# A change to a kernel

A Trainium2 kernel in raw Bass for eight cores. Each change is traced through the code before it is run; then its result is given, and at the end why.

## The inputs

From the reference program:

~~~python
kernel_name = 'mk_seq_postln_d1_jaxref_1024_d17573'
def setup_inputs(seed: int = 0):
    np.random.seed(seed)
    _w = jnp.asarray
    def _L0_attn_setup():
        import math
        import jax, jax.numpy as jnp
        import numpy as np
        DIM = 1024
        HID = 2048
        QKD = 128
        GSZ = 256
        NUM_BUCKETS = 32
        MAX_DIST = 128
        def _rel_pos_bias(rel_emb):
            pos = jnp.arange(GSZ)
            n = -(pos[None, :] - pos[:, None])
            nb = NUM_BUCKETS // 2
            ret = (n < 0).astype(jnp.int32) * nb
            n = jnp.abs(n)
            max_exact = nb // 2
            is_small = n < max_exact
            val_large = max_exact + (jnp.log(jnp.maximum(n, 1).astype(jnp.float32) / max_exact) / math.log(MAX_DIST / max_exact) * (nb - max_exact)).astype(jnp.int32)
            val_large = jnp.minimum(val_large, nb - 1)
            bucket = ret + jnp.where(is_small, n, val_large)
            return rel_emb[bucket, 0] * QKD ** 0.5
        key = jax.random.key(seed)
        ks = jax.random.split(key, 10)
        return {'x': jax.random.normal(ks[0], (4, 4096, DIM), dtype=jnp.float32), 'norm_g': jnp.ones((DIM,), jnp.float32), 'norm_b': jnp.zeros((DIM,), jnp.float32), 'W_h': 0.02 * jax.random.normal(ks[1], (DIM, HID * 2), jnp.float32), 'b_h': jnp.zeros((HID * 2,), jnp.float32), 'W_qk': 0.02 * jax.random.normal(ks[2], (DIM, QKD), jnp.float32), 'b_qk': jnp.zeros((QKD,), jnp.float32), 'qk_gamma': 1.0 + 0.02 * jax.random.normal(ks[3], (4, QKD), jnp.float32), 'qk_beta': jnp.zeros((4, QKD), jnp.float32), 'rel_emb': 0.02 * jax.random.normal(ks[4], (NUM_BUCKETS, 1), jnp.float32), 'W_o': 0.02 * jax.random.normal(ks[5], (HID, DIM), jnp.float32), 'b_o': jnp.zeros((DIM,), jnp.float32)}
    _L0_attn_in = _L0_attn_setup()
    def _L0_ffn_setup():
        import jax, jax.numpy as jnp
        import numpy as np
        HIDDEN = 1024
        INTER = 4096
        key = jax.random.key(seed)
        k1, k2, k3, k4, k5 = jax.random.split(key, 5)
        hidden_states = jax.random.normal(k1, (4, 2048, HIDDEN), dtype=jnp.float32)
        W1 = jax.random.normal(k2, (HIDDEN, INTER), dtype=jnp.float32) * (1.0 / np.sqrt(HIDDEN))
        b1 = jax.random.normal(k3, (INTER,), dtype=jnp.float32) * 0.02
        W2 = jax.random.normal(k4, (INTER, HIDDEN), dtype=jnp.float32) * (1.0 / np.sqrt(INTER))
        b2 = jax.random.normal(k5, (HIDDEN,), dtype=jnp.float32) * 0.02
        return {'hidden_states': hidden_states, 'W1': W1, 'b1': b1, 'W2': W2, 'b2': b2}
    _L0_ffn_in = _L0_ffn_setup()
    _d = {
        "L0_attn_x": _L0_attn_in["x"],
        "L0_attn_norm_g": _L0_attn_in["norm_g"],
        "L0_attn_norm_b": _L0_attn_in["norm_b"],
        "L0_attn_W_h": _L0_attn_in["W_h"],
        "L0_attn_b_h": _L0_attn_in["b_h"],
        "L0_attn_W_qk": _L0_attn_in["W_qk"],
        "L0_attn_b_qk": _L0_attn_in["b_qk"],
        "L0_attn_qk_gamma": _L0_attn_in["qk_gamma"],
        "L0_attn_qk_beta": _L0_attn_in["qk_beta"],
        "L0_attn_rel_emb": _L0_attn_in["rel_emb"],
        "L0_attn_W_o": _L0_attn_in["W_o"],
        "L0_attn_b_o": _L0_attn_in["b_o"],
        "L0_ffn_W1": _L0_ffn_in["W1"],
        "L0_ffn_b1": _L0_ffn_in["b1"],
        "L0_ffn_W2": _L0_ffn_in["W2"],
        "L0_ffn_b2": _L0_ffn_in["b2"],
    }
    _x0 = _d["L0_attn_x"]
    _d["L0_attn_x"] = jax.random.normal(jax.random.fold_in(jax.random.key(seed), 1), (8, 4096, 1024), dtype=_x0.dtype)
    del _x0
    return _d
~~~

## The kernel

This version passes the check below. Parts that the changes do not touch are left out, as marked.

~~~python
import numpy as np
import ml_dtypes
import concourse.bass as bass
import concourse.mybir as mybir
from concourse.bass_utils import run_bass_kernel_spmd
F32 = mybir.dt.float32
BF16 = mybir.dt.bfloat16
AF = mybir.ActivationFunctionType
ALU = mybir.AluOpType
DM = 1024
HID = 2048
QKD = 128
# ... lines 13 to 18 left out
NB = 8
# ... lines 20 to 29 left out
def unit_at(t, s):
    if t >= 8:
        return 4 * t + s
    return t // 4 * 8 + s * 4 + t % 4 if s < 2 else s * 8 + t
# ... lines 34 to 43 left out
def block_at(slot_of, u):
    for b in range(NB):
# ... lines 46 to 48 left out
def build_program():
    nc = bass.Bass("TRN2", target_bir_lowering=False, dynamic_dma_scratch_size=4096)
# ... lines 51 to 68 left out
    nf_sp = dtmp("nf_sp", [NB, 128, 4096], BF16)
    v_sp = dtmp("v_sp", [NT, 128, HID], BF16)
    hd_sp = dtmp("hd_sp", [NB, 128, 1536], BF16)
# ... lines 72 to 107 left out
    gated = at("gated", o, 16 * 512, BF16)
    gsum = at("gsum", o + 16384, 3 * 1024, BF16)
# ... lines 110 to 127 left out
    w1_at = wg_at + [o + 65536 + 7168 * k for k in range(3)] + [wo_at + 7168 * k for k in range(4)] + [o]
    w1 = [at(f"w1s{k}", w1_at[k], 3584, BF16) for k in range(16)]
    xs = [at("xs0", o + 32768, 7 * 2048, BF16), at("xs1", o + 87040, 7 * 2048, BF16)]
    h1st = at("h1st", o + 8192, 2 * 4096, BF16)
    snp = at("snp", o + 24576, 512, F32)
    snu3 = at("snu3", o + 26624, 512, F32)
    snu2 = at("snu2", o + 28672, 2 * 512, F32)
    b2 = at("b2s", o + 61440, 1024, F32)
    w2_at = [o + 32768 + 7168 * k for k in range(4)] + w1_at[:12]
    w2 = [at(f"w2s{k}", w2_at[k], 3584, BF16) for k in range(16)]
    g0_at = [o + 115712, o + 119808, o + 123904, wo_at + 28672, 68608, 72704, 76800]
    hg = [[at(f"hg0{q}", g0_at[q], 2048, BF16) for q in range(7)],
          [at(f"hg1{q}", o + 87040 + 4096 * q, 2048, BF16) for q in range(7)]]
    x3_at = [80896, 84992, o, o + 4096] + [o + 8192 + 4096 * k for k in range(4)]
    x3 = [at(f"x3{k}", x3_at[k], 1024, F32) for k in range(8)]
    pb = []
    for i in range(8):
        pb.append(nc.alloc_psum_tensor(f"pb{i}", [128, 512], F32))
    pT = pb[6][:, 0:256].bitcast(BF16)
    pT7 = pb[7][:, 0:256].bitcast(BF16)
    def sem(name):
        return nc.alloc_semaphore(name)
    def sems(name, n):
        return [nc.alloc_semaphore(f"{name}{i}") for i in range(n)]
    d_prm, d_id, d_wqk, d_row = (sem(n) for n in ("d_prm", "d_id", "d_wqk", "d_row"))
    d_x = sems("d_x", XR)
    d_wv = sems("d_wv", 2)
    d_bv = sems("d_bv", 2)
    d_wgo = sems("d_wgo", 4)
    d_nf = sems("d_nf", 4)
    d_nfb = sem("d_nfb")
    d_vst = sems("d_vst", 3)
    d_hst = sems("d_hst", 2)
    d_hr = sems("d_hr", 2)
    d_v = sem("d_v")
    d_xr = sems("d_xr", 4)
    d_x2o = sems("d_x2o", 4)
    d_x2bo = sems("d_x2bo", 2)
    d_wc = sems("d_wc", 8)
    d_w12 = sems("d_w12", 8)
    d_xs = sems("d_xs", 4)
    d_h1o = sems("d_h1o", 2)
    d_hg = sems("d_hg", 2)
    d_x2r = sems("d_x2r", 4)
    d_out = sems("d_out", 4)
# ... lines 173 to 179 stand in the diff
    def ring(t, n):
        return t % n, t // n
    def wt(eng, s, v):
        if v > 0:
            eng.wait_ge(S[s] if isinstance(s, str) else s, v)
    def bn_stats(ve, src, k):
        c = (k % 4) * 12
        wt(ve, "s_mv", k - 3)
        ve.bn_stats(bnst[:, c:c + 6], src[:, 0:512]).then_inc(S["s_bn"], 1)
        ve.bn_stats(bnst[:, c + 6:c + 12], src[:, 512:1024]).then_inc(S["s_bn"], 1)
        ve.wait_ge(S["s_bn"], 2 * k + 2)
        wt(ve, "s_nm", k - 7)
        m = (k % 8) * 2
        ve.bn_aggr(mv[:, m:m + 2], bnst[:, c:c + 12]).then_inc(S["s_mv"], 1)
    def rs_chain(gp, k):
        j, m = k % 8, (k % 8) * 2
        gp.wait_ge(S["s_mv"], k + 1)
        if k >= NT + 8:
            wt(gp, "s_x2f", min(k - NT - 7, NT))
            wt(gp, "s_no3", k - 2 * NT - 7)
        gp.tensor_scalar(veps[:, j:j + 1], mv[:, m + 1:m + 2], EPS, None, ALU.add).then_inc(S["s_ve"], 1)
        gp.wait_ge(S["s_ve"], k + 1)
        gp.tensor_tensor(rstd[:, j:j + 1], veps[:, j:j + 1], mhalf[:], ALU.pow).then_inc(S["s_rs"], 1)
        gp.wait_ge(S["s_rs"], k + 1)
        gp.tensor_scalar(nmr[:, j:j + 1], mv[:, m:m + 1], rstd[:, j:j + 1], -1.0, ALU.mult, ALU.mult).then_inc(S["s_nm"], 1)
    def tile3(g, j):
        return 8 * (g // 4) + 4 * j + g % 4
    def nfm_tok(t, c):
        b, i = divmod(t, 4)
        o_ = b % 4 * 4096 + c * 512 + i * 128
        return nfr[:, o_:o_ + 128]
    def nfr_free(eng, t):
        if t >= 16 and t % 4 == 0:
            b = t // 4 - 4
            eng.wait_ge(S["s_vmm"], unit_at(4 * b + 3, 3) + 1)
            eng.wait_ge(d_nf[b % 4], 16)
    def wo_q(k, q):
# ... lines 217 to 222 stand in the diff
    def emit_sync(sy):
        def load_bv(s):
            if s >= 2:
                sy.wait_ge(d_bv[s % 2], 16)
            sy.dma_start(out=bv[:, s * 512:(s + 1) * 512],
                         in_=bass.AP(bv_h.tensor, s * 512, [[0, 128], [1, 512]])).then_inc(d_bv[s % 2], 16)
        def load_x(t):
            i, n = ring(t, XR)
            wt(sy, "s_n0", t - 2 if t < 8 else t - XR + 1)
            sy.dma_start(out=xt[:, i * 1024:(i + 1) * 1024], in_=x_h[t * 128:(t + 1) * 128, :]).then_inc(d_x[i], 16)
        def store_nf(b):
            sy.wait_ge(S["s_nfa"], 4 * b + 4)
            sy.wait_ge(S["s_nfd"], 4 * b + 4)
            i = b % 4
            sy.dma_start(out=nf_sp[b, :, :], in_=nfr[:, i * 4096:(i + 1) * 4096]).then_inc(d_nf[i], 16)
        def store_v(q):
            i, n = ring(q, 3)
            sy.wait_ge(S["s_vsi"], 4 * q + 4)
            src = vst[:, i * 2048:(i + 1) * 2048]
            if q < 8:
                t0, s = unit(4 * q)
                dst = bass.AP(v_sp.tensor, t0 * 128 * HID + s * 512, [[HID, 128], [128 * HID, 4], [1, 512]])
            else:
                dst = v_sp[q, :, :]
            sy.dma_start(out=dst, in_=src).then_inc(d_vst[i], 16)
        def store_h(b):
            i, n = ring(b, 2)
            sy.wait_ge(S["s_hd"], b + 1)
            sy.dma_start(out=hd_sp[b, :, :], in_=hst[:, i * 1536:(i + 1) * 1536]).then_inc(d_hst[i], 16)
        def load_nfb(b):
            sy.wait_ge(d_nf[b % 4], 16 * (b // 4 + 1))
            sy.dma_start(out=nfb[:], in_=nf_sp[b, :, :]).then_inc(d_nfb, 16)
        def load_heads(b):
            i, n = ring(b, 2)
            wt(sy, d_hst[i], 16 * (b // 2 + 1))
            sy.dma_start(out=hring[i][:], in_=hd_sp[b, :, :]).then_inc(d_hr[i], 16)
        def load_v(t):
            i = t % 4
            sy.dma_start(out=vb[:, i * 2048:(i + 1) * 2048], in_=v_sp[t, :, :]).then_inc(d_v, 16)
        for t in range(3):
            load_x(t)
        for u in range(0, NU + 6):
            for t in range(3, NT):
                if t_slot(t - 5 if t >= 5 else 0) == u:
# ... lines 267 to 273 left out
            for b in range(NB):
# ... lines 275 to 278 left out
            if u == 119:
                sy.wait_ge(S["s_T"], NT)
                load_heads(0)
                sy.wait_ge(S["s_vmm"], unit_at(19, 3) + 1)
                wt(sy, d_nf[0], 32)
# ... lines 284 to 288 left out
        sy.wait_ge(S["s_vmm"], NU)
        sy.wait_ge(S["s_vad"], NU)
        sy.wait_ge(S["s_lkv"], NU)
        sy.wait_ge(S["s_hd"], NB)
        sy.wait_ge(S["s_lkT"], NB)
# ... lines 294 to 300 left out
        def store_x2(t):
            i = t % 4
            sy.wait_ge(S["s_x2bf"], t + 1)
            sy.dma_start(out=x2b_sp[t * 128:(t + 1) * 128, :],
                         in_=x2bf[:, t % 2 * 1024:(t % 2 + 1) * 1024]).then_inc(d_x2bo[t % 2], 16)
            sy.wait_ge(S["s_x2f"], t + 1)
            sy.dma_start(out=x2_sp[t * 128:(t + 1) * 128, :], in_=xr[:, i * 1024:(i + 1) * 1024]).then_inc(d_x2o[i], 16)
        def load_xs(p, q):
# ... lines 309 to 312 left out
            dst = bass.AP(xs[p % 2], q * 2048, [[7 * 2048, 128], [512, 4], [1, 512]])
# ... lines 314 to 320 left out
        sy.dma_start(out=bo[:], in_=bass.AP(bo_h.tensor, 0, [[0, 128], [1, 1024]])).then_inc(d_row, 16)
        sy.wait_ge(d_nf[3], 32)
# ... lines 323 to 325 left out
        for b in range(NB):
# ... lines 327 to 332 left out
            sy.wait_ge(S["s_gp3"], 8 * b + 8)
            if b + 1 < NB:
                sy.wait_ge(S["s_nfs"], 4 * b + 4)
                load_nfb(b + 1)
                sy.wait_ge(S["s_q"], 16 * b + 16)
                for t in range(4 * b + 4, 4 * b + 8):
                    load_v(t)
                if b + 2 < NB:
                    load_heads(b + 2)
            else:
# ... lines 343 to 345 left out
                sy.wait_ge(S["s_god"], 8 * NB)
                sy.wait_ge(S["s_gev"], 8 * NB)
# ... lines 348 to 351 left out
            if b + 1 < NB:
                load_xr(4 * b + 4)
            store_x2(4 * b + 1)
            if b + 1 < NB:
                load_xr(4 * b + 5)
        sy.wait_ge(S["s_wo"], 14 * NB)
# ... lines 358 to 362 left out
        sy.dma_start(out=b2[:], in_=bass.AP(b2_h.tensor, 0, [[0, 128], [1, 1024]])).then_inc(d_row, 16)
        def store_h1(r):
# ... lines 365 to 368 left out
            dst = bass.AP(h1_sp.tensor, 4 * p * 4 * 262144 + j * 256, [[2048, 128], [262144, 16], [1, 256]])
            sy.dma_start(out=dst, in_=bass.AP(h1st, i * 4096, [[8192, 128], [256, 16], [1, 256]])).then_inc(d_h1o[i], 16)
# ... lines 371 to 433 left out
    def emit_gpsimd(gp):
# ... lines 435 to 441 left out
        def norm0(t):
# ... lines 443 to 448 left out
            gp.tensor_scalar(n0[:, (t % 2) * 1024:(t % 2 + 1) * 1024], xt[:, i * 1024:(i + 1) * 1024],
                             rstd[:, j:j + 1], nmr[:, j:j + 1], ALU.mult, ALU.add).then_inc(S["s_n0"], 1)
        def heads(b):
            i, n = ring(b, 2)
            gp.wait_ge(S["s_qks"], b + 1)
            gp.wait_ge(S["s_init"], 1)
            wt(gp, "s_lkT", b)
            gp.tensor_scalar(lkfm[:], qkf[:], gs[:, 3:4], bs[:, 3:4], ALU.mult, ALU.add).then_inc(S["s_lk"], 1)
            if n:
                wt(gp, d_hst[i], 16 * n)
            for k, h in ((0, 0), (1, 2)):
                gp.tensor_scalar(hst[:, i * 1536 + k * 512:i * 1536 + (k + 1) * 512], qkf[:],
                                 gs[:, h:h + 1], bs[:, h:h + 1], ALU.mult, ALU.add)
            gp.tensor_scalar(hst[:, i * 1536 + 1024:i * 1536 + 1536], qkf[:],
                             gs[:, 1:2], bs[:, 1:2], ALU.mult, ALU.add).then_inc(S["s_hd"], 1)
        def sums_left(w, n, sem_, k):
            q = lambda i: w[:, 512 * i:512 * i + 512]
            if k == 0:
                gp.tensor_tensor(q(4), q(3), q(2), ALU.add).then_inc(sem_, 1)
            elif k == 1:
                gp.wait_ge(sem_, 4 * n + 1)
                gp.tensor_tensor(q(3), q(0), q(3), ALU.subtract).then_inc(sem_, 1)
            elif k == 2:
                gp.tensor_tensor(q(5), q(4), q(0), ALU.subtract).then_inc(sem_, 1)
            else:
                gp.wait_ge(sem_, 4 * n + 3)
                gp.tensor_tensor(q(6), q(1), q(5), ALU.subtract).then_inc(sem_, 1)
        for t in range(NT):
            norm0(t)
            if t == 0:
                gp.dma_start(out=wqk[:], in_=wqk_h[:, :]).then_inc(d_wqk, 16)
            if t in (1, 4, 6):
                load_wv((1, 4, 6).index(t) + 1)
            if t % 4 == 1 and t >= 5:
                heads(t // 4 - 1)
            if 8 <= t < 16:
                wt(gp, d_wgo[t % 4], 16 * ((t - 8) // 4))
                gp.dma_start(out=wgs[t - 8][:, 0:2048], in_=wg_h[t - 8, :, :]).then_inc(d_wgo[t % 4], 16)
            if 17 <= t < 25:
                k = t - 17
                gp.wait_ge(d_wgo[k % 4], 16 * (k // 4 + 2))
                gp.dma_start(out=wos[k][:], in_=wo_h[k, :, :]).then_inc(d_wgo[k % 4], 16)
            if 12 <= t < 28:
                n, h = divmod(t - 12, 2)
                gp.wait_ge(d_wgo[n % 4], 16 * (n // 4 + 1))
                for k in (2 * h, 2 * h + 1):
                    sums_left(wgs[n], n, S["s_wgs"], k)
        heads(7)
# ... lines 497 to 518 stand in the diff
            gp.wait_ge(d_hst[i], 64)
            gp.wait_ge(d_nf[2 + i], 32)
        for k in range(6):
            gp.wait_ge(d_wgo[k % 4], 16 * (k // 4 + 3))
            gp.tensor_tensor(wo_q(k, 4), wo_q(k, 3), wo_q(k, 0), ALU.subtract).then_inc(S["s_wotp"], 1)
            gp.wait_ge(S["s_wotp"], 4 * k + 1)
            gp.tensor_tensor(wo_q(k, 5), wo_q(k, 2), wo_q(k, 4), ALU.subtract).then_inc(S["s_wotp"], 1)
            gp.tensor_tensor(wo_q(k, 3), wo_q(k, 2), wo_q(k, 3), ALU.subtract).then_inc(S["s_wotp"], 1)
            gp.wait_ge(S["s_wotp"], 4 * k + 3)
            gp.tensor_tensor(wo_q(k, 6), wo_q(k, 1), wo_q(k, 5), ALU.subtract).then_inc(S["s_wotp"], 1)
        def sums_w1(k):
            gp.wait_ge(d_w12[k % 8], 16 * (k // 8 + 1))
            for i in range(4):
                sums_left(w1[k], k, S["s_w1s"], i)
        def sums_w2(k):
            q = lambda i: w2[k][:, 512 * i:512 * i + 512]
            gp.wait_ge(d_w12[k % 8], 16 * (k // 8 + 3))
            gp.tensor_tensor(q(4), q(3), q(0), ALU.subtract).then_inc(S["s_w2s"], 1)
            gp.wait_ge(S["s_w2s"], 4 * k + 1)
            gp.tensor_tensor(q(3), q(2), q(3), ALU.subtract).then_inc(S["s_w2s"], 1)
            gp.tensor_tensor(q(5), q(2), q(4), ALU.subtract).then_inc(S["s_w2s"], 1)
            gp.wait_ge(S["s_w2s"], 4 * k + 3)
            gp.tensor_tensor(q(6), q(1), q(5), ALU.subtract).then_inc(S["s_w2s"], 1)
        def x_plus(t):
            i, n = ring(t, 4)
            if t == 0:
                gp.wait_ge(d_row, 32)
                gp.tensor_scalar(bo[:], bo[:], 0.5, None, ALU.mult).then_inc(S["s_initp"], 1)
                gp.wait_ge(S["s_initp"], 2)
            gp.wait_ge(d_xr[i], 16 * (n + 1))
            gp.tensor_tensor(xr[:, i * 1024:(i + 1) * 1024], xr[:, i * 1024:(i + 1) * 1024], bo[:],
                             ALU.add).then_inc(S["s_xb"], 1)
        def x2(t):
            i, k = t % 4, (NT + t) % 8
            v = xr[:, i * 1024:(i + 1) * 1024]
            rs_chain(gp, NT + t)
            gp.wait_ge(S["s_nm"], NT + t + 1)
            wt(gp, d_x2bo[t % 2], 16 * (t // 2))
            if t == 0:
                gp.wait_ge(d_vst[1], 16 * 11)
                gp.wait_ge(d_vst[2], 16 * 10)
            gp.tensor_scalar(x2bf[:, t % 2 * 1024:(t % 2 + 1) * 1024], v, rstd[:, k:k + 1], nmr[:, k:k + 1],
                             ALU.mult, ALU.add).then_inc(S["s_x2bf"], 1)
            gp.wait_ge(S["s_x2bf"], t + 1)
            gp.tensor_scalar(v, v, rstd[:, k:k + 1], nmr[:, k:k + 1], ALU.mult, ALU.add).then_inc(S["s_x2f"], 1)
        def cast_w(k):
            src, dst = (w1_h, w1_sp) if k < 16 else (w2_h, w2_sp)
            wt(gp, d_wc[k % 8], 16 * (k // 8))
            gp.dma_start(out=dst[k % 16, :, :], in_=src[k % 16, :, :]).then_inc(d_wc[k % 8], 16)
        for b in range(NB):
            for t in range(4 * b, 4 * b + 4):
                if t < 28:
# ... lines 571 to 577 stand in the diff
            sums_w1(k)
            if k:
                x2(27 + k)
        for k in range(5, 16):
            sums_w1(k)
        for k in range(12, 16):
            gp.wait_ge(S["s_p3"], 4 * k - 30)
            cast_w(16 + k)
        for k in range(16):
            sums_w2(k)
        def add_b2(g):
            gp.wait_ge(d_x2r[g % 4], 32 * (g // 4 + 1))
            for j in range(2):
                i = (2 * g + j) % 8
                gp.tensor_tensor(x3[i][:], x3[i][:], b2[:], ALU.add).then_inc(S["s_b2"], 1)
        gp.wait_ge(d_row, 48)
        add_b2(0)
        for g in range(16):
            if g + 1 < 16:
                add_b2(g + 1)
            for j in range(2):
                rs_chain(gp, 2 * NT + 2 * g + j)
    def emit_tensor(te):
        def transposes(t):
            te.wait_ge(S["s_n0"], t + 1)
            if t == 0:
                te.wait_ge(d_id, 16)
            wt(te, "s_nfa", t)
            wt(te, "s_nfd", t)
            j = (t % 2) * 1024
            for c in range(8):
                dst = pT[:, c * 128:(c + 1) * 128] if c < 4 else pT7[:, (c - 4) * 128:(c - 3) * 128]
                mm = te.transpose(dst, n0[:, j + c * 128:j + (c + 1) * 128], ident[:])
            mm.then_inc(S["s_T"], 1)
        def qk(b):
            te.wait_ge(d_wqk, 16)
            n = 1 + max(t for t in range(NT) if t_slot(t) <= qk_slot(b))
            wt(te, "s_nfa", n)
            wt(te, "s_nfd", n)
            for c in range(8):
                o_ = b % 4 * 4096 + c * 512
                mm = te.matmul(pb[7][:], wqk[:, c * 128:(c + 1) * 128], nfr[:, o_:o_ + 512],
                               start=(c == 0), stop=(c == 7))
            mm.then_inc(S["s_qk"], 1)
        def lk_transpose(b):
# ... lines 623 to 626 left out
        def v_unit(u):
# ... lines 628 to 637 left out
            mm.then_inc(S["s_vmm"], 1)
# ... lines 639 to 646 left out
        def sim(k):
            b, g = divmod(k, 2)
            wt(te, d_hr[b % 2], 16 * (b // 2 + 1))
            if k == 0:
                te.wait_ge(S["s_qks"], NB)
                te.wait_ge(S["s_nfd"], NT)
            wt(te, "s_sma", k)
# ... lines 654 to 660 left out
            mm.then_inc(S["s_sim"], 1)
        for u in range(NU):
            for t in tiles_at(u):
                for b in range(NB):
# ... lines 665 to 689 left out
        def prodg(bank, n, qa, qb, first, last_):
            for c in range(4):
                w_ = qa * 512 + c * 128
                mm = te.matmul(bank[:, 0:256], wgs[n][:, w_:w_ + 128], g_rhs(c, qb),
                               start=(first and c == 0), stop=(last_ and c == 3), skip_group_check=True)
# ... lines 695 to 700 left out
        def g_p3(N):
            te.wait_ge(S["s_gc22"], N + 1)
            prodg(gate_c(N), N % 8, 6, 2, False, True).then_inc(S["s_gp3"], 1)
        def quad_mm(b, e, k):
            if k == 0:
                te.wait_ge(d_v, 64 * (b + 1))
                te.wait_ge(S["s_att"], 2 * b + 2)
# ... lines 708 to 710 left out
            if e % 2:
                wt(te, "s_god", 8 * b + e // 2)
            else:
                wt(te, "s_gev", 8 * b + e // 2)
# ... lines 715 to 723 left out
            mm.then_inc(S["s_q"], 1)
        def prodo(bank, b, j, qa, qb, first, last_):
            for k in range(8):
                if qa < 4:
                    odd, tile = ((1, 0), (0, 0), (0, 1), (1, 1))[qa]
                    o_ = (2 * k + odd) * 512 + (2 * j + tile) * 128
                    left = gated[:, o_:o_ + 128]
                else:
                    left = gsum[:, (qa - 4) * 1024 + k * 128:(qa - 4) * 1024 + (k + 1) * 128]
                if b == 0 and j == 0:
                    te.wait_ge(d_wgo[k % 4], 16 * (k // 4 + 3))
                    if qb >= 3 and k >= 6:
                        te.wait_ge(S["s_wotd"], 4 * (k - 6) + 4)
                    elif qb >= 3:
                        te.wait_ge(S["s_wotp"], 4 * k + 4)
                if j == 0 and qa < 2:
                    te.wait_ge(S["s_god" if qa == 0 else "s_gev"], 8 * b + k + 1)
                mm = te.matmul(bank[:], left, wo_q(k, qb), start=(first and k == 0), stop=(last_ and k == 7),
                               skip_group_check=True)
            mm.then_inc(S["s_wo"], 1)
        for b in range(NB):
            R = 14 * b
            for n in range(9):
                N = 8 * b + n
                A, B, C = pb[4 + n % 2], pb[2 if N else 6], gate_c(N)
                if n < 8:
                    if n == 0:
                        te.wait_ge(d_nfb, 16 * (b + 1))
# ... lines 752 to 756 left out
                    if b and n < 2:
                        te.wait_ge(S["s_r"], R - 7 if n == 0 else R)
                    prodg(A, n, 0, 0, True, False).then_inc(S["s_gp1"], 1)
                    if N == 0:
                        for u in range(NU - LAG, NU - 4):
                            linkv_unit(u)
                        te.wait_ge(S["s_lkt"], NB)
                        te.wait_ge(S["s_nfa"], NT)
                    wt(te, "s_gc11", N)
                    if n == 0 and b:
                        te.wait_ge(S["s_r"], R - 5)
                    if N == 1:
                        te.wait_ge(S["s_lbd"], 2)
                    prodg(B, n, 1, 1, True, True).then_inc(S["s_gp2"], 1)
                    if N == 0:
                        for u in range(NU - 4, NU):
                            linkv_unit(u)
                if n:
                    g_p4(N - 1)
                    quad_mm(b, 2 * n - 1, 2 * (n - 1))
                if n < 8:
                    te.wait_ge(S["s_gnp"], N + 1)
                    if n == 0:
                        te.wait_ge(S["s_nfs"], 4 * b + 2)
                    prodg(A, n, 5, 5, False, False).then_inc(S["s_gp6"], 1)
                if n:
                    g_p3(N - 1)
                if n < 8:
                    wt(te, "s_gc12", N - 1)
                    if n == 0 and b:
                        te.wait_ge(S["s_r"], R - 1)
                    if N == 0:
                        te.wait_ge(S["s_sma"], 2)
                    if N == 1:
                        te.wait_ge(S["s_gc11"], 1)
                    prodg(C, n, 4, 4, True, False).then_inc(S["s_gp5"], 1)
                if n:
                    quad_mm(b, 2 * n - 2, 2 * (n - 1) + 1)
                if n < 8:
                    te.wait_ge(S["s_gnu2"], N + 1)
                    if n == 0:
                        te.wait_ge(S["s_nfs"], 4 * b + 4)
                    prodg(A, n, 3, 3, False, False).then_inc(S["s_gp7"], 1)
                if n in (2, 4) and b + 1 < NB:
                    sim(2 * b + 1 + n // 2)
            for j in range(2):
                R = 14 * b + 7 * j
                A, B, C = pb[4 + j], pb[2], pb[3]
                wt(te, "s_gs21", 8 * b + 7 + j)
                prodo(A, b, j, 0, 0, True, False)
                if j == 0:
                    te.wait_ge(S["s_gc11"], 8 * b + 8)
# ... lines 809 to 815 stand in the diff
                    te.wait_ge(S["s_gc12"], 8 * b + 7)
                else:
# ... lines 818 to 827 stand in the diff
        def prod1(bank, n, qa, qb, first, last_):
            a, x = w1[n % 16], xs[n // 16 % 2]
            for c in range(4):
                mm = te.matmul(bank[:], a[:, qa * 512 + c * 128:qa * 512 + (c + 1) * 128],
                               x[:, qb * 2048 + c * 512:qb * 2048 + (c + 1) * 512],
                               start=(first and c == 0), stop=(last_ and c == 3), skip_group_check=True)
            return mm
        def p4(n):
            te.wait_ge(S["s_nu3"], n + 1)
            prod1(pb[4 + n % 2], n, 2, 6, False, True).then_inc(S["s_p4"], 1)
        def p3(n):
            te.wait_ge(S["s_c22"], n + 1)
            prod1(pb[6 + n % 2], n, 6, 2, False, True).then_inc(S["s_p3"], 1)
        for n in range(64):
            A, B, C = pb[4 + n % 2], pb[n % 2], pb[6 + n % 2]
            if n == 0:
                te.wait_ge(S["s_gc12"], 8 * NB)
                te.wait_ge(S["s_att"], 2 * NB)
                te.wait_ge(S["s_god"], 8 * NB)
                te.wait_ge(S["s_gev"], 8 * NB)
            p, k = divmod(n, 16)
            if n < 2:
                te.wait_ge(S["s_r"], 14 * NB - 7 + 7 * n)
            if n < 16:
                te.wait_ge(S["s_w1s"], 4 * n + 4)
            if k == 0:
                for q in range(4):
                    te.wait_ge(d_xs[q], 16 * (p + 1))
            wt(te, "s_c21", n - 1)
            prod1(A, n, 0, 0, True, False).then_inc(S["s_p1"], 1)
            wt(te, "s_c11", n - 1)
            prod1(B, n, 1, 1, True, True).then_inc(S["s_p2"], 1)
            if n:
                p4(n - 1)
            te.wait_ge(S["s_np"], n + 1)
            if k == 0:
                te.wait_ge(S["s_xsum"], 4 * p + 2)
            prod1(A, n, 5, 5, False, False).then_inc(S["s_p6"], 1)
            if n:
                p3(n - 1)
            wt(te, "s_c12", n - 1)
            prod1(C, n, 4, 4, True, False).then_inc(S["s_p5"], 1)
            te.wait_ge(S["s_nu2"], n + 1)
            if k == 0:
                te.wait_ge(S["s_xsum"], 4 * p + 4)
# ... lines 873 to 875 left out
        def prod2(bank, g, qa, qb, first, last_):
            h = hg[g % 2][qa]
            for k in range(16):
                if g == 0 and first:
# ... lines 880 to 882 left out
                mm = te.matmul(bank[:], h[:, k * 128:(k + 1) * 128], w2[k][:, qb * 512:(qb + 1) * 512],
                               start=(first and k == 0), stop=(last_ and k == 15), skip_group_check=True)
            return mm
        for g in range(16):
            A, B, C, D = pb[2 + g % 2], pb[g % 2], pb[6 + g % 2], pb[4 + g % 2]
            if g == 0:
                te.wait_ge(S["s_r"], 14 * NB)
# ... lines 890 to 906 left out
    def emit_scalar(sc):
# ... lines 908 to 931 left out
        def snap_gnp(N):
            sc.wait_ge(S["s_gp1"], N + 1)
            wt(sc, "s_gc11", N)
            if N == 0:
                for i in range(2, 4):
                    sc.wait_ge(d_nf[i], 32)
# ... lines 938 to 951 left out
        def silu21(N):
            sc.wait_ge(S["s_gp4"], N + 1)
            wt(sc, "s_god", N)
# ... lines 955 to 960 left out
        for b in range(NB):
# ... lines 962 to 979 left out
        def h1_q(n, q):
            return bass.AP(h1st, (n // 2 % 2) * 4096 + q * 256 + (n % 2) * 128, [[8192, 128], [1024, 4], [1, 128]])
# ... lines 982 to 1004 left out
    def emit_vector(ve):
# ... lines 1006 to 1014 left out
        def nfm_evict(t):
            ve.wait_ge(S["s_T"], t + 1)
            nfr_free(ve, t)
            for c in range(4, 8):
                a = ve.tensor_scalar(nfm_tok(t, c), pT7[:, (c - 4) * 128:(c - 3) * 128],
                                     prm[:, P_NG + c:P_NG + c + 1], prm[:, P_NB + c:P_NB + c + 1],
                                     ALU.mult, ALU.add)
            a.then_inc(S["s_nfd"], 1)
        def attn_add(k):
            ve.wait_ge(S["s_sim"], k + 1)
            wt(ve, "s_att", k)
            if k == 0:
                ve.wait_ge(S["s_init"], 2)
            ve.tensor_tensor(sims[:], pb[7][:], biasT[:], ALU.add).then_inc(S["s_sma"], 1)
        def attn_sq(k):
            b, g = divmod(k, 2)
            ve.wait_ge(S["s_sma"], k + 1)
            if b >= 2:
                wt(ve, "s_q", 16 * (b - 1))
            if k == 2:
                ve.wait_ge(d_nf[3], 32)
            ve.scalar_tensor_tensor(attnT[b % 2][:, g * 512:(g + 1) * 512], sims[:], 0.0, sims[:],
                                    ALU.max, ALU.mult).then_inc(S["s_att"], 1)
        for t in range(3):
            stats_a(t)
        for u in range(NU):
# ... lines 1041 to 1047 left out
            if (b := block_at(lkt_slot, u)) is not None:
                ve.wait_ge(S["s_lkT"], b + 1)
                if b >= 2:
                    wt(ve, "s_lkv", unit_at(4 * (b - 2) + 3, 3) + 1)
# ... lines 1052 to 1055 left out
            ve.wait_ge(S["s_vmm"], u + 1)
            wt(ve, "s_vsi", u - 2)
            ve.tensor_tensor(vtmp[:, (u % 3) * 512:(u % 3 + 1) * 512], pb[4 + u % 2][:],
                             bv[:, s * 512:(s + 1) * 512], ALU.add).then_inc(S["s_vad"], 1)
            if u in (122, 125):
                attn_add((u - 122) // 3)
            if u in (123, 126):
                attn_sq((u - 123) // 3)
        def c11g(N):
            ve.wait_ge(S["s_gp2"], N + 1)
            ve.wait_ge(S["s_gnp"], N + 1)
            wt(ve, "s_gev", N - 1)
            ve.tensor_tensor(g1[:, N % 2 * 512:N % 2 * 512 + 256], pb[2 if N else 6][:, 0:256], gnp[:],
                             ALU.add).then_inc(S["s_gc11"], 1)
        def c12g(N):
            ve.wait_ge(S["s_gp3"], N + 1)
            ve.wait_ge(S["s_gnu2"], N + 1)
            ve.tensor_tensor(g1[:, N % 2 * 512 + 256:(N % 2 + 1) * 512], pb[6 if N % 2 else 3 if N else 7][:, 0:256],
                             gnu2[:, N % 2 * 256:(N % 2 + 1) * 256], ALU.add).then_inc(S["s_gc12"], 1)
        def c22g(N):
            ve.wait_ge(S["s_gp5"], N + 1)
            ve.wait_ge(S["s_gnu3"], N + 1)
            ve.tensor_tensor(g2[:, 256:512], pb[6 if N % 2 else 3 if N else 7][:, 0:256], gnu3[:], ALU.add).then_inc(S["s_gc22"], 1)
        def product_odd(N):
            e = 2 * (N % 8) + 1
            ve.wait_ge(S["s_q"], 2 * N + 1)
            ve.wait_ge(S["s_gs21"], N + 1)
            ve.tensor_tensor(gated[:, e * 512:(e + 1) * 512], pb[1][:], g2[:], ALU.mult).then_inc(S["s_god"], 1)
        def product_even(N):
            e = 2 * (N % 8)
            ve.wait_ge(S["s_q"], 2 * N + 2)
            ve.wait_ge(S["s_gs1"], N + 1)
            ve.tensor_tensor(gated[:, e * 512:(e + 1) * 512], pb[0][:], g1[:, N % 2 * 512:(N % 2 + 1) * 512],
                             ALU.mult).then_inc(S["s_gev"], 1)
        def wo_sums(k, h):
            if h == 0:
                ve.wait_ge(d_wgo[k % 4], 16 * (k // 4 + 3))
                if k == 6:
                    ve.wait_ge(S["s_vsi"], NU)
                    for i in range(2):
                        ve.wait_ge(d_hst[i], 64)
                ve.tensor_tensor(wo_q(k, 4), wo_q(k, 3), wo_q(k, 0), ALU.subtract).then_inc(S["s_wotd"], 1)
                ve.wait_ge(S["s_wotd"], 4 * k - 23)
                ve.tensor_tensor(wo_q(k, 5), wo_q(k, 2), wo_q(k, 4), ALU.subtract).then_inc(S["s_wotd"], 1)
            else:
# ... lines 1101 to 1129 stand in the diff
            bank, t, h, after = ((4 + j, ta, 0, 0), (2, ta, 0, 1), (4 + j, ta, 1, 0), (3, tb, 1, 0), (4 + j, tb, 1, 4),
                                 (3, ta, 1, 3), (4 + j, tb, 0, 0))[k]
            ve.wait_ge(S["s_wo"], R + k + 1)
            if k == 0:
                ve.wait_ge(S["s_xb"], tb + 1)
            if after:
                ve.wait_ge(S["s_r"], R + after)
            if k in (0, 2, 3, 6):
                ve.scalar_tensor_tensor(x_half(t, h), x_half(t, h), 2.0, pb[bank][:], ALU.mult,
                                        ALU.add).then_inc(S["s_r"], 1)
            else:
                ve.tensor_tensor(x_half(t, h), pb[bank][:], x_half(t, h), ALU.add).then_inc(S["s_r"], 1)
        def stats2(t):
            ve.wait_ge(S["s_r"], 7 * (t // 2) + 6 + t % 2)
            bn_stats(ve, xr[:, t % 4 * 1024:(t % 4 + 1) * 1024], NT + t)
        def x_sum(p, k):
            q = lambda i: xs[p % 2][:, 2048 * i:2048 * i + 2048]
            for i in ((3, 0), (2,), (), (1,))[k]:
                ve.wait_ge(d_xs[i], 16 * (p + 1))
            if k in (1, 3):
                ve.wait_ge(S["s_xsum"], 4 * p + k)
            o_, a_, b_ = ((4, 3, 0), (5, 2, 4), (3, 2, 3), (6, 1, 5))[k]
            ve.tensor_tensor(q(o_), q(a_), q(b_), ALU.subtract).then_inc(S["s_xsum"], 1)
        for b in range(NB):
            for n in range(9):
                N = 8 * b + n
                if n:
                    c22g(N - 1)
                if n < 8:
                    c11g(N)
                if N == 0:
                    ve.wait_ge(S["s_lkv"], NU)
                    ve.wait_ge(S["s_vsi"], NU)
                    ve.wait_ge(d_vst[2], 16 * 10)
                    for s in range(2, 4):
                        ve.tensor_copy(linkv[:, s * 512:(s + 1) * 512], pb[s][:]).then_inc(S["s_lbd"], 1)
                if n:
                    product_odd(N - 1)
                    c12g(N - 1)
                if b + 1 < NB and n in (3, 5):
                    attn_add(2 * b + 2 + n // 5)
                if b + 1 < NB and n in (4, 6):
                    attn_sq(2 * b + 2 + n // 6)
                if b == 0 and n in (1, 2, 7, 8):
                    wo_sums(6 + n // 7, (n + 1) % 2 if n < 3 else n - 7)
# ... lines 1175 to 1194 stand in the diff
            add_wo(b, 1, 1)
            add_wo(b, 1, 2)
            if b == NB - 1:
                x_sum(0, 0)
            add_wo(b, 1, 3)
            add_wo(b, 1, 4)
            if b == NB - 1:
                x_sum(0, 1)
            else:
                stats2(t + 1)
            add_wo(b, 1, 5)
            if b == NB - 1:
                x_sum(0, 2)
            else:
                stats2(t + 2)
            add_wo(b, 1, 6)
            if b == NB - 1:
                x_sum(0, 3)
                stats2(t + 1)
            else:
                stats2(t + 3)
        def h1_q(n, q):
            return bass.AP(h1st, (n // 2 % 2) * 4096 + q * 256 + (n % 2) * 128, [[8192, 128], [1024, 4], [1, 128]])
        def c11(n):
            r = n // 2
            ve.wait_ge(S["s_p2"], n + 1)
            ve.wait_ge(S["s_np"], n + 1)
            if r >= 2:
                wt(ve, d_h1o[r % 2], 16 * (r // 2))
            ve.tensor_tensor(h1_q(n, 0), pb[n % 2][:], snp[:], ALU.add).then_inc(S["s_c11"], 1)
        def c12(n):
            ve.wait_ge(S["s_p3"], n + 1)
            ve.wait_ge(S["s_nu2"], n + 1)
            ve.tensor_tensor(h1_q(n, 2), pb[6 + n % 2][:], snu2[:, (n % 2) * 512:(n % 2 + 1) * 512],
                             ALU.add).then_inc(S["s_c12"], 1)
        def c22(n):
            ve.wait_ge(S["s_p5"], n + 1)
            ve.wait_ge(S["s_nu3"], n + 1)
            ve.tensor_tensor(h1_q(n, 3), pb[6 + n % 2][:], snu3[:], ALU.add).then_inc(S["s_c22"], 1)
        def relu1(r):
            o_ = (r % 2) * 4096
            ve.wait_ge(S["s_c12"], 2 * r + 2)
            for lo, w in ((0, 256), (512, 512)):
                v = bass.AP(h1st, o_ + lo, [[8192, 128], [1024, 4], [1, w]])
                i_ = ve.tensor_scalar(v, v, 0.0, None, ALU.max)
            i_.then_inc(S["s_rl"], 1)
        def h_sum(g, k):
# ... lines 1242 to 1244 left out
            elif k != 1:
                wt(ve, "s_hsum", 4 * g + (1 if k == 2 else 3))
            o_, a_, b_, op = ((4, 3, 2, ALU.add), (3, 0, 3, ALU.subtract), (5, 4, 0, ALU.subtract),
                              (6, 1, 5, ALU.subtract))[k]
# ... lines 1249 to 1267 left out
        def add3(g, k):
# ... lines 1269 to 1276 left out
            ve.tensor_tensor(x_, pb[bank + g % 2][:], x_, ALU.add).then_inc(S["s_ad"], 1)
# ... lines 1278 to 1280 left out
        def norm3(g, j):
# ... lines 1282 to 1284 left out
            ve.tensor_scalar(x3[t % 8][:], x3[t % 8][:], mv[:, 2 * k:2 * k + 1], rstd[:, k:k + 1],
                             ALU.subtract, ALU.mult).then_inc(S["s_no3"], 1)
# ... lines 1287 to 1385 left out
~~~

## The check

Each version is built for the chip and then run in the instruction-level simulator with its race detector on. The run must end, and the outputs must be finite and agree with the reference within bounds. A version can fail by a data race, a semaphore race, a deadlock, NaN or inf, wrong values, a read of memory that it has not written, or a refusal by the build. The simulator fills memory that was never written with NaN and refuses most reads of bytes that still belong to an earlier tile.

## Change 1, to the kernel above

~~~diff
--- before.py
+++ after.py
@@ -173,7 +173,7 @@
     names = ("s_init s_initp s_bn s_mv s_ve s_rs s_nm s_n0 s_T s_nfa s_nfd s_vmm s_vad s_vsi s_lkv s_qk s_qks "
              "s_lk s_hd s_lkT s_lkt s_wgs s_nfs s_lba s_lbd "
              "s_gp1 s_gp2 s_gp4 s_gp6 s_gp3 s_gp5 s_gp7 s_gnp s_gnu2 s_gnu3 s_gc11 s_gc12 s_gc22 s_gs1 s_gs21 "
-             "s_q s_god s_gev s_sim s_sma s_att s_gsum s_wotp s_wotd s_wo s_r s_xb s_x2f s_x2bf "
+             "s_q s_god s_gev s_sim s_sma s_att s_gsum s_gsp s_wotp s_wotd s_wo s_r s_xb s_x2f s_x2bf "
              "s_w1s s_xsum s_p1 s_p2 s_p6 s_p5 s_p7 s_p4 s_p3 s_np s_nu2 s_nu3 s_c21 s_c11 s_c12 s_c22 s_rl "
              "s_w2s s_b2 s_hsum s_q1 s_q2 s_q6 s_q5 s_q7 s_q3 s_q4 s_ad s_no3").split()
     S = {n: sem(n) for n in names}
@@ -217,6 +217,11 @@
         if q < 4:
             return wos[k][:, q * 512:(q + 1) * 512]
         return wot[3 * k + q - 4][:]
+    def g_quarter(j, q):
+        odd, tile = ((1, 0), (0, 0), (0, 1), (1, 1))[q]
+        return bass.AP(gated, odd * 512 + (2 * j + tile) * 128, [[8192, 128], [1024, 8], [1, 128]])
+    def g_sum(i):
+        return bass.AP(gsum, (i - 4) * 1024, [[3072, 128], [128, 8], [1, 128]])
     def x_half(t, h):
         o_ = t % 4 * 1024 + h * 512
         return xr[:, o_:o_ + 512]
@@ -497,22 +502,42 @@
         def quarter(q):
             c, h = q
             return bass.AP(nfb, c * 2048 + h * 256, [[4096, 128], [512, 4], [1, 256]])
-        def nf_sums(b):
+        def nf_sums(b, k):
             b11, b21, b12, b22 = (quarter(q) for q in ((0, 0), (1, 0), (0, 1), (1, 1)))
             r = lambda i: bass.AP(nfs, (i - 4) * 1024, [[3072, 128], [256, 4], [1, 256]])
-            gp.wait_ge(d_nfb, 16 * (b + 1))
-            if b == 0:
-                gp.wait_ge(S["s_vmm"], unit_at(23, 3) + 1)
-                gp.wait_ge(d_nf[1], 32)
+            if k == 0:
+                gp.wait_ge(d_nfb, 16 * (b + 1))
+                if b == 0:
+                    gp.wait_ge(S["s_vmm"], unit_at(23, 3) + 1)
+                    gp.wait_ge(d_nf[1], 32)
+                else:
+                    gp.wait_ge(S["s_gp3"], 8 * b)
+                gp.tensor_tensor(r(4), b12, b11, ALU.subtract).then_inc(S["s_nfs"], 1)
+            elif k == 1:
+                gp.wait_ge(S["s_nfs"], 4 * b + 1)
+                gp.tensor_tensor(r(5), b22, r(4), ALU.subtract).then_inc(S["s_nfs"], 1)
+            elif k == 2:
+                gp.tensor_tensor(b12, b22, b12, ALU.subtract).then_inc(S["s_nfs"], 1)
             else:
-                gp.wait_ge(S["s_gp3"], 8 * b)
-            gp.tensor_tensor(r(4), b12, b11, ALU.subtract).then_inc(S["s_nfs"], 1)
-            gp.wait_ge(S["s_nfs"], 4 * b + 1)
-            gp.tensor_tensor(r(5), b22, r(4), ALU.subtract).then_inc(S["s_nfs"], 1)
-            gp.tensor_tensor(b12, b22, b12, ALU.subtract).then_inc(S["s_nfs"], 1)
-            gp.wait_ge(S["s_nfs"], 4 * b + 3)
-            gp.tensor_tensor(r(6), b21, r(5), ALU.subtract).then_inc(S["s_nfs"], 1)
-        nf_sums(0)
+                gp.wait_ge(S["s_nfs"], 4 * b + 3)
+                gp.tensor_tensor(r(6), b21, r(5), ALU.subtract).then_inc(S["s_nfs"], 1)
+        def g_sums(b, k):
+            if k == 0:
+                gp.wait_ge(S["s_god"], 8 * b + 8)
+                gp.wait_ge(S["s_gev"], 8 * b + 8)
+                gp.wait_ge(S["s_wo"], 14 * b + 4)
+                gp.tensor_tensor(g_sum(4), g_quarter(1, 3), g_quarter(1, 2), ALU.add).then_inc(S["s_gsp"], 1)
+            elif k == 1:
+                gp.wait_ge(S["s_gsp"], 4 * b + 1)
+                gp.tensor_tensor(g_sum(5), g_sum(4), g_quarter(1, 0), ALU.subtract).then_inc(S["s_gsp"], 1)
+            elif k == 2:
+                gp.tensor_tensor(g_quarter(1, 3), g_quarter(1, 0), g_quarter(1, 3), ALU.subtract).then_inc(S["s_gsp"], 1)
+            else:
+                gp.wait_ge(S["s_gsp"], 4 * b + 2)
+                gp.wait_ge(S["s_wo"], 14 * b + 6)
+                gp.tensor_tensor(g_sum(6), g_quarter(1, 1), g_sum(5), ALU.subtract).then_inc(S["s_gsp"], 1)
+        for k in range(4):
+            nf_sums(0, k)
         gp.wait_ge(S["s_lkv"], NU)
         gp.wait_ge(S["s_vsi"], NU)
         for i in range(2):
@@ -571,7 +596,12 @@
                     cast_w(t)
                 x_plus(t)
             if b + 1 < NB:
-                nf_sums(b + 1)
+                nf_sums(b + 1, 0)
+            for k in range(4):
+                g_sums(b, k)
+            if b + 1 < NB:
+                for k in range(1, 4):
+                    nf_sums(b + 1, k)
                 for t in range(4 * b, 4 * b + 4):
                     x2(t)
         for k in range(5):
@@ -809,7 +839,7 @@
                 else:
                     te.wait_ge(S["s_r"], R - 5)
                 prodo(B, b, j, 1, 1, True, True)
-                te.wait_ge(S["s_gsum"], 8 * b + 4 * j + 2)
+                te.wait_ge(S["s_gsp" if j else "s_gsum"], 4 * b + 2)
                 te.wait_ge(S["s_r"], R + 1)
                 prodo(A, b, j, 5, 5, False, False)
                 if j == 0:
@@ -818,10 +848,10 @@
                     te.wait_ge(S["s_r"], R - 1)
                 prodo(C, b, j, 4, 4, True, False)
                 te.wait_ge(S["s_r"], R + 3)
-                te.wait_ge(S["s_gsum"], 8 * b + 4 * j + 3)
+                te.wait_ge(S["s_gsp" if j else "s_gsum"], 4 * b + 3)
                 prodo(A, b, j, 3, 3, False, False)
                 te.wait_ge(S["s_r"], R + 4)
-                te.wait_ge(S["s_gsum"], 8 * b + 4 * j + 4)
+                te.wait_ge(S["s_gsp" if j else "s_gsum"], 4 * b + 4)
                 prodo(C, b, j, 6, 2, False, True)
                 te.wait_ge(S["s_r"], R + 5)
                 prodo(A, b, j, 2, 6, False, True)
@@ -1101,29 +1131,19 @@
                 ve.tensor_tensor(wo_q(k, 3), wo_q(k, 2), wo_q(k, 3), ALU.subtract).then_inc(S["s_wotd"], 1)
                 ve.wait_ge(S["s_wotd"], 4 * k - 21)
                 ve.tensor_tensor(wo_q(k, 6), wo_q(k, 1), wo_q(k, 5), ALU.subtract).then_inc(S["s_wotd"], 1)
-        def g_quarter(j, q):
-            odd, tile = ((1, 0), (0, 0), (0, 1), (1, 1))[q]
-            return bass.AP(gated, odd * 512 + (2 * j + tile) * 128, [[8192, 128], [1024, 8], [1, 128]])
-        def g_sums(b, j, k):
-            d = lambda i: bass.AP(gsum, (i - 4) * 1024, [[3072, 128], [128, 8], [1, 128]])
-            q = lambda i: g_quarter(j, i)
-            first = 8 * b + 4 * j
+        def g_sums(b, k):
             if k == 0:
                 ve.wait_ge(S["s_god"], 8 * b + 8)
                 ve.wait_ge(S["s_gev"], 8 * b + 8)
-                if j:
-                    ve.wait_ge(S["s_wo"], 14 * b + 4)
-                ve.tensor_tensor(d(4), q(3), q(2), ALU.add).then_inc(S["s_gsum"], 1)
+                ve.tensor_tensor(g_sum(4), g_quarter(0, 3), g_quarter(0, 2), ALU.add).then_inc(S["s_gsum"], 1)
             elif k == 1:
-                ve.wait_ge(S["s_gsum"], first + 1)
-                ve.tensor_tensor(d(5), d(4), q(0), ALU.subtract).then_inc(S["s_gsum"], 1)
+                ve.wait_ge(S["s_gsum"], 4 * b + 1)
+                ve.tensor_tensor(g_sum(5), g_sum(4), g_quarter(0, 0), ALU.subtract).then_inc(S["s_gsum"], 1)
             elif k == 2:
-                ve.tensor_tensor(q(3), q(0), q(3), ALU.subtract).then_inc(S["s_gsum"], 1)
+                ve.tensor_tensor(g_quarter(0, 3), g_quarter(0, 0), g_quarter(0, 3), ALU.subtract).then_inc(S["s_gsum"], 1)
             else:
-                ve.wait_ge(S["s_gsum"], first + 2)
-                if j:
-                    ve.wait_ge(S["s_wo"], 14 * b + 6)
-                ve.tensor_tensor(d(6), q(1), d(5), ALU.subtract).then_inc(S["s_gsum"], 1)
+                ve.wait_ge(S["s_gsum"], 4 * b + 2)
+                ve.tensor_tensor(g_sum(6), g_quarter(0, 1), g_sum(5), ALU.subtract).then_inc(S["s_gsum"], 1)
         def add_wo(b, j, k):
             R = 14 * b + 7 * j
             ta, tb = 4 * b + 2 * j, 4 * b + 2 * j + 1
@@ -1175,20 +1195,16 @@
                 if n:
                     product_even(N - 1)
             t = 4 * b
-            g_sums(b, 0, 0)
+            g_sums(b, 0)
             add_wo(b, 0, 0)
-            g_sums(b, 0, 1)
+            g_sums(b, 1)
             add_wo(b, 0, 1)
-            g_sums(b, 0, 2)
-            g_sums(b, 0, 3)
+            g_sums(b, 2)
+            g_sums(b, 3)
             add_wo(b, 0, 2)
             add_wo(b, 0, 3)
-            g_sums(b, 1, 0)
             add_wo(b, 0, 4)
-            g_sums(b, 1, 1)
             add_wo(b, 0, 5)
-            g_sums(b, 1, 2)
-            g_sums(b, 1, 3)
             add_wo(b, 0, 6)
             add_wo(b, 1, 0)
             stats2(t)
~~~

### Trace

1. Hunks in order.
   - Names: adds semaphore `s_gsp`.
   - Helpers: `g_quarter(j, q)` and `g_sum(i)` move to outer scope, over `gated` (8192 bf16 per row) and `gsum` (3 slots of 1024).
   - Pool: `nf_sums` is split by `k`, and a new `g_sums(b, k)` computes the j=1 sums from `gated` into `gsum`, on `s_gsp`.
   - Pool main loop: `nf_sums(b+1, 0)`, then four `g_sums`, then `nf_sums` 1 to 3, then `x2`.
   - PE: three waits choose `s_gsp` for j=1 and `s_gsum` for j=0, with 4 counts per block.
   - Vector: `g_sums` keeps only j=0, and the j=1 calls between `add_wo(b,0,3)` and `add_wo(b,0,6)` are gone.

2. Names and addressing. `g_quarter` uses `gated` and `g_sum` uses `gsum`, both made in `build_program` before the emitters run. Quarter (1,3) has offset 512 + 3·128 = 896, then 8 steps of 1024, so its last element is 7·1024 + 896 + 127 = 8191, inside the row of 8192. `g_sum(6)` starts at 2048 and ends at 3071, inside 3072. Pool operands are all SBUF bf16, so the PSUM prohibition is not touched. Legal.

3. Counts. Vector raises `s_gsum` four times per block and Pool raises `s_gsp` four times. PE waits 4b+2, 4b+3 and 4b+4 on the matching one. For b=0, j=1 these are 2, 3, 4 on `s_gsp`; for b=3 they are 14, 15, 16; for b=7 they are 30, 31, 32 with a total of 32. The old waits 8b+4j+2 to 8b+4j+4 map exactly. Other uses of `s_gsum` in left-out lines cannot be checked here; none stands in the printed code.

4. Can the Pool order deadlock? Block b on Pool: `x_plus`, then `nf_sums(b+1,0)`, which needs `s_gp3 >= 8b+8` and `d_nfb`. The sync queue issues `load_nfb(b+1)` after `s_gp3 >= 8b+8` and `s_nfs >= 4b+4`; the latter was raised by `nf_sums(b, 3)`, earlier on Pool. These need no j=1 product of block b. Then `g_sums` needs `s_wo >= 14b+4` and 14b+6, which are j=0 products fed by Vector's `s_gsum`. PE's j=1 sums products then wait on Pool, and Pool's `nf_sums(b+1, 1)` onward feeds only block b+1.

5. Does `x2` now come too late for anyone? `stats2` of block b runs bn_stats with k = 32+4b+i, whose wait is `s_nm >= k-7`; for i=2 that is 4b+27, reached through tile 4b-6 of the second norm, in block b-2 for b at least 2. `x2` of block b-1 precedes `g_sums(b, 0)` on Pool. In block 7, no `nf_sums` runs and the four `g_sums` come before `sums_w1`; `s_wo` 102 and 104 come from j=0 products. No cycle in the printed lines.

6. `gated` hazards. Pool k=0 waits `s_god >= 8b+8` and `s_gev >= 8b+8`, so every element it reads is written. Vector's in-place write at k=2 is quarter (0,3), columns 128 to 255 of odd rows; Pool's quarters use columns 256 to 511. Disjoint. Pool's in-place write of quarter (1,3) follows its own reads at k=0 on the same partitions, and k=1's wait on `s_gsp >= 4b+1` has already covered k=0's completion. PE reads quarter (1,3) after `s_gsp >= 4b+3`. The next block's `product_odd` on Vector follows `add_wo(b,1,6)`, which waits `s_wo >= 14b+14`; that follows PE's wait on `s_gsp` 4b+4. Closed.

7. `gsum` slots against PE. PE's product order for j=0 is qa = 0, 1, 5, 4, 3, 6, 2, so `s_wo` reaches 14b+3 after slot 5 is read, 14b+4 after slot 4 and 14b+6 after slot 6. Pool writes slots 4 and 5 after 14b+4 and slot 6 after 14b+6. PE's reads of all three slots are protected.

8. `gsum` slots against Vector, which now also reads them from another engine. Slot 4: Vector k=1 reads `g_sum(4)` and raises `s_gsum` to 4b+2; PE waits that before qa=5, and so before 14b+4. Pool's overwrite of slot 4 is ordered. Slot 6: Vector writes it at k=3, raising 4b+4, and PE waits 4b+4 before the sixth product; Pool writes after 14b+6. Ordered.

9. Slot 5: Vector k=3 is `ve.tensor_tensor(g_sum(6), g_quarter(0, 1), g_sum(5), ALU.subtract)`, a read of slot 5. Pool k=1 is `gp.tensor_tensor(g_sum(5), g_sum(4), g_quarter(1, 0), ALU.subtract)`, a write of slot 5. Is the read ordered before the write? Pool's chain is `s_gsp >= 4b+1`, from its k=0, which waited `s_wo >= 14b+4`. What does PE need to raise the fourth count?

10. For b=0, j=0, R=0: before qa=5 PE waits `s_gsum >= 2` and `s_r >= 1`; before qa=4 it waits `s_gc12 >= 7`. It then raises `s_wo` to 4. `s_gsum >= 2` covers Vector k=0 and k=1 only. `s_r >= 1` covers `add_wo(0,0,0)`, which sits before k=1. Vector's order is k=0, add 0, k=1, add 1, k=2, k=3, add 2. The waits `s_r >= R+3` and `s_gsum >= 4b+3` come before the fifth product, after the fourth count. So k=3 on Vector has no path into `s_wo >= 4`.

11. Any other path? Pool's other waits in this block before k=1, among them `s_god`, `s_gev`, `d_nfb`, `s_gp3` and the `x_plus` ones, are all fed by work not downstream of Vector's k=3 in this block. The wait `s_wo >= 14b+6`, which would imply `s_gsum >= 4b+4`, stands only at Pool k=3, after the write of slot 5. Middle trip b=3: Pool writes slot 5 after `s_wo >= 46`, PE having waited `s_gsum >= 14`, while Vector's read raises `s_gsum` to 16. Same gap.

12. The removed arrangement had both accesses on Vector, where the j=1 k=1 write followed the j=0 k=3 read in one strict FIFO. The Trainium skill's architecture page says engines run in parallel and synchronize only through semaphores, so that order does not carry to Pool. In likely timing Vector's read may end first, since PE runs sixteen matmuls and Pool a whole sum in between; that is timing, not ordering.

13. Forecast: the counts, addresses, Pool queue and PE-side protection hold. The first fault met is in block 0: Pool's write of `gsum` slot 5 against Vector's read of it for `g_sum(6)`, with no chain of waits between them. It recurs in every block. A race detector that follows semaphore order should report it as a data race; passing remains possible only if it judges by actual overlap in time.

Verdict before the run: it fails with a data race (chance of passing: 10 in 100).

### Result

The version failed with a data race.

~~~text
RaceCondition: Single-core race (core 0)
WRITE(gsum_83) without proper synchronization with prior op READ(gsum_83) which is DVE instruction #433, but this WRITE is only synchronized with DVE instructions through #430.
Prior Instruction I-16972 : DVE TensorTensor out=[dt.bfloat16@gsum_83_set+2048:[[3072, 128], [1, 1024]]] in=[dt.bfloat16@gated_82_set:[[8192, 128], [1024, 8], [1, 128]], dt.bfloat16@gsum_83_set+1024:[[3072, 128], [1, 1024]]] op=AluOpType.subtract  update:S[s_gsum]++1
Current Instruction I-1674 :  PL TensorTensor out=[dt.bfloat16@gsum_83_set+1024:[[3072, 128], [1, 1024]]] in=[dt.bfloat16@gsum_83_set:[[3072, 128], [1, 1024]], dt.bfloat16@gated_82_set+768:[[8192, 128], [1024, 8], [1, 128]]] op=AluOpType.subtract  update:S[s_gsp]++1
~~~

## Trying a fix

Steps 9 and 10 found it: I-1674 is Pool's k=1 write of `gsum` at 1024, and I-16972, DVE #433, is Vector's k=3 read there. A repair can put `s_gsum >= 4b+4` before that write; Pool's k=0 writes slot 4 and needs no such wait.

~~~diff
--- before.py
+++ after.py
@@ -530,4 +530,5 @@
             elif k == 1:
                 gp.wait_ge(S["s_gsp"], 4 * b + 1)
+                gp.wait_ge(S["s_gsum"], 4 * b + 4)
                 gp.tensor_tensor(g_sum(5), g_sum(4), g_quarter(1, 0), ALU.subtract).then_inc(S["s_gsp"], 1)
             elif k == 2:
~~~

The count 4b+4 is raised by Vector's k=3, so its read of slot 5 ends before Pool writes. Vector reaches k=3 using only j=0 products and `s_xb`, raised earlier on Pool, so no cycle appears. Its next increment comes from block b+1, in order after the counted ones. Reuse in the next block is held by `s_wo >= 14b+14`, after PE's wait for `s_gsp` 4b+4. The remaining risk lies in left-out lines. Chance of passing: 90 in 100.

The patched version passed the check.

The run confirms that the added wait closes the fault. The patched version passed the check and was not run on a chip. The patch cures the fault and gives up only the freedom of Pool's k=1, and of what follows it, to run before Vector's k=3 has finished. "using only j=0 products and `s_xb`" is too narrow: Vector's k=0 also waits for `s_god` and `s_gev`, which Pool's k=0 awaited before.

## Why change 1 failed

The deciding rule, from the Trainium skill's architecture page, is that engines run in parallel and only semaphores order them. In the passing kernel both accesses were on Vector, and the later write also waited `first + 1` = 8b+5 on `s_gsum`, past the read's increment 8b+4. Nothing then kept a chip from overwriting slot 5 before Vector had read it.

The trace in hindsight. The forecast was right. Steps 9 to 11 decided it, and their counts hold: for b=3, 46, 14 and 16.

Step 3 left open other users of `s_gsum` in left-out lines. The pass of the patched version settles, for the check, the doubts about counts, deadlock and the other `gsum` slots. The trace named no second fault, and the run showed none.

To carry over. When half of a chain of sums on a shared scratch buffer moves to another engine with a semaphore of its own, check every slot for the old engine's last read, not only the matmuls' reads. Of other engines' accesses, a wait on a later consumer's count covers only what that consumer's waits, directly or through other engines, had reached before it issued the instruction that raises that count.
